# A change to a kernel

A Trainium2 kernel in Tile for eight cores. Each change is traced through the code before it is run; then its result is given, and at the end why.

## The inputs

From the reference program:

~~~python
kernel_name = 'mk_sandwich_d1_jaxref_r8_cba5d4'
~~~

The reference program's inputs, by name, type and shape, before any split over the cores:

~~~text
L0_attn_x: bfloat16 [16, 256, 256]
L0_attn_Wq_w: bfloat16 [256, 256]
L0_attn_Wdkv_w: bfloat16 [64, 256]
L0_attn_Wuk_w: bfloat16 [256, 64]
L0_attn_Wuv_w: bfloat16 [256, 64]
L0_attn_Wo_w: bfloat16 [256, 256]
L0_ffn_router_w: bfloat16 [256, 8]
L0_ffn_gate_up_w: bfloat16 [8, 256, 256]
L0_ffn_down_w: bfloat16 [8, 128, 256]
L0_ffn_shared_gate_w: bfloat16 [256, 128]
L0_ffn_shared_up_w: bfloat16 [256, 128]
L0_ffn_shared_down_w: bfloat16 [128, 256]
~~~

## The kernel

This version passes the check below. Lines that stand in the diff are not repeated here, as marked.

~~~python
import concourse.bass as bass
import concourse.tile as tile
from concourse import mybir
from contextlib import ExitStack
F32 = mybir.dt.float32
F16 = mybir.dt.float16
BF16 = mybir.dt.bfloat16
ACT = mybir.ActivationFunctionType
ALU = mybir.AluOpType
EPS = 1e-5
def input_shard_spec():
    return {"L0_attn_x": (("core_a", "core_b", "hbm"), None, None)}
def kernel(tc, ins, outs):
    nc = tc.nc
    out = outs[0]
    x_d = ins["L0_attn_x"]
    with ExitStack() as es:
        cst = es.enter_context(tc.tile_pool(name="cst", bufs=1))
        wrk = es.enter_context(tc.tile_pool(name="wrk", bufs=2))
        pss = es.enter_context(tc.tile_pool(name="pss", bufs=4, space=bass.MemoryType.PSUM))
        psc = es.enter_context(tc.tile_pool(name="psc", bufs=2, space=bass.MemoryType.PSUM))
        psy = es.enter_context(tc.tile_pool(name="psy", bufs=2, space=bass.MemoryType.PSUM))
        def bank(pool, name, dt=F32):
# ... lines 24 to 47 stand in the diff
        tri = cst.tile([128, 128], F16, name="tri")
        mhalf = cst.tile([128, 1], F32, name="mhalf")
        st_all = cst.tile([128, 16, 9], F32, name="st_all")
        zw = cst.tile([128, 512], F16, name="zw")
        nc.vector.memset(zw[:], 0.0)
        def ident(t):
            nc.vector.memset(t[:], 0.0)
            nc.gpsimd.affine_select(out=t[:], in_=t[:], compare_op=ALU.not_equal, fill=1.0, base=0, pattern=[[-1, 128]], channel_multiplier=1)
        nc.vector.memset(st_all[:], 0.0)
        nc.vector.memset(st_all[:, :, 8:9], 256.0 * EPS)
# ... lines 58 to 270 stand in the diff
~~~

## The check

Each version is built for the chip and then run in the instruction-level simulator with its race detector on. The run must end, and the outputs must be finite and agree with the reference within bounds. A version can fail by a data race, a semaphore race, a deadlock, NaN or inf, wrong values, a read of memory that it has not written, or a refusal by the build. The simulator fills memory that was never written with NaN and refuses most reads of bytes that still belong to an earlier tile. Tile gives a tile its slot at its first write; tiles of one tag take their slots in the order in which the code first writes them, while other ready work may be reordered; a deadlock over slots is found when the kernel is built.

## Change 1, to the kernel above

~~~diff
--- before.py
+++ after.py
@@ -24,24 +24,24 @@
             return pool.tile([128, 512 if dt == F32 else 1024], dt, tag="b", name=name)
         x_sb = cst.tile([128, 4, 256], BF16, name="x_sb")
         xv = x_d[:, :, :].rearrange("s (t p) c -> p (s t) c", p=128)
-        def wload(eng, name, shape, ap):
+        def wload(name, shape, ap):
             t = cst.tile(shape, BF16, name=name)
-            eng.dma_start(out=t[:], in_=ap)
+            nc.sync.dma_start(out=t[:], in_=ap)
             return t
         rows = lambda w: w[:, :].rearrange("(k p) c -> p k c", p=128)
         nc.sync.dma_start(out=x_sb[:, 0:2, :], in_=xv[:, 0:2, :])
-        wq = wload(nc.scalar, "wq", [128, 2, 256], rows(ins["L0_attn_Wq_w"]))
-        wdkv = wload(nc.sync, "wdkv", [64, 256], ins["L0_attn_Wdkv_w"][:, :])
-        wuk = wload(nc.scalar, "wuk", [128, 2, 64], rows(ins["L0_attn_Wuk_w"]))
+        wuk = wload("wuk", [128, 2, 64], rows(ins["L0_attn_Wuk_w"]))
+        wq = wload("wq", [128, 2, 256], rows(ins["L0_attn_Wq_w"]))
+        wdkv = wload("wdkv", [64, 256], ins["L0_attn_Wdkv_w"][:, :])
+        wo = wload("wo", [128, 2, 256], rows(ins["L0_attn_Wo_w"]))
+        wuv = wload("wuv", [128, 2, 64], rows(ins["L0_attn_Wuv_w"]))
         nc.sync.dma_start(out=x_sb[:, 2:4, :], in_=xv[:, 2:4, :])
-        wo = wload(nc.sync, "wo", [128, 2, 256], rows(ins["L0_attn_Wo_w"]))
-        wuv = wload(nc.sync, "wuv", [128, 2, 64], rows(ins["L0_attn_Wuv_w"]))
-        wr = wload(nc.sync, "wr", [128, 2, 8], rows(ins["L0_ffn_router_w"]))
-        wsg = wload(nc.sync, "wsg", [128, 2, 128], rows(ins["L0_ffn_shared_gate_w"]))
-        wsu = wload(nc.sync, "wsu", [128, 2, 128], rows(ins["L0_ffn_shared_up_w"]))
-        wsd = wload(nc.sync, "wsd", [128, 256], ins["L0_ffn_shared_down_w"][:, :])
-        wgu = wload(nc.sync, "wgu", [128, 8, 2, 256], ins["L0_ffn_gate_up_w"][:, :, :].rearrange("e (k p) f -> p e k f", p=128))
-        wdn = wload(nc.sync, "wdn", [128, 8, 256], ins["L0_ffn_down_w"][:, :, :].rearrange("e i d -> i e d"))
+        wr = wload("wr", [128, 2, 8], rows(ins["L0_ffn_router_w"]))
+        wsg = wload("wsg", [128, 2, 128], rows(ins["L0_ffn_shared_gate_w"]))
+        wsu = wload("wsu", [128, 2, 128], rows(ins["L0_ffn_shared_up_w"]))
+        wsd = wload("wsd", [128, 256], ins["L0_ffn_shared_down_w"][:, :])
+        wgu = wload("wgu", [128, 8, 2, 256], ins["L0_ffn_gate_up_w"][:, :, :].rearrange("e (k p) f -> p e k f", p=128))
+        wdn = wload("wdn", [128, 8, 256], ins["L0_ffn_down_w"][:, :, :].rearrange("e i d -> i e d"))
         idb = cst.tile([128, 128], BF16, name="idb")
         idh = cst.tile([128, 128], F16, name="idh")
         idf = cst.tile([128, 128], F32, name="idf")
@@ -58,213 +58,365 @@
         nc.vector.memset(mhalf[:], -0.5)
         ident(idb)
         ident(idh)
-        nc.vector.memset(tri[:], 0.0)
-        nc.gpsimd.affine_select(out=tri[:], in_=tri[:], compare_op=ALU.is_ge, fill=-60000.0, base=0, pattern=[[1, 128]], channel_multiplier=-1)
+        nc.vector.memset(tri[:], 1.0)
+        nc.gpsimd.affine_select(out=tri[:], in_=tri[:], compare_op=ALU.is_ge, fill=0.0, base=0, pattern=[[1, 128]], channel_multiplier=-1)
         ident(idf)
         ke = cst.tile([64, 2, 256], F16, name="ke")
         nc.vector.memset(ke[:], 0.0)
         v_sb = cst.tile([128, 4, 16, 17], F16, name="v_sb")
         nc.gpsimd.memset(v_sb[:, :, :, 16:17], 1.0)
         wps = bank(pss, "warm")
-        for _ in range(6):
+        for _ in range(7):
             nc.tensor.matmul(wps[:], zw[:, 0:128], zw[:], start=True, stop=True)
-        def stats(i, src, name):
+        OPS = []
+        BASE = [0.0]
+        BY = {}
+        def op(name, eng, dur, deps, fn, alloc=None, reads=(), after=(), boost=0.0):
+            o = dict(name=name, eng=eng, dur=dur, deps=list(deps), fn=fn, alloc=alloc, reads=list(reads), after=list(after), boost=boost + BASE[0])
+            OPS.append(o)
+            BY[name] = o
+        C = {}
+        def sb(key, shape, dt, bufs=8):
+            tag = "_".join(w for w in key.split(".") if not w.isdigit())
+            C[key] = wrk.tile(shape, dt, tag=tag, name=tag, bufs=bufs)
+            return C[key]
+        def ps(pool, key, dt=F32):
+            C[key] = bank(pool, key.replace(".", "_"), dt)
+            return C[key]
+        def copy(eng, o, i):
+            return nc.scalar.copy(o, i) if eng == "A" else nc.vector.tensor_copy(o, i)
+        def cd(eng, cols):
+            return 0.07 + cols * (0.00083 if eng == "A" else 0.00104)
+        def pe(n, cols):
+            return n * max(cols / 1900.0, 0.04) + 0.02
+        def stats(tag, i, src, src_dep, reads=(), r_out=None, boost=0.0):
             st = st_all[:, i, :]
-            mv = wrk.tile([128, 2], F32, tag="mv_" + name, name="mv_" + name, bufs=4)
-            nc.vector.bn_stats(st[:, 0:6], src)
-            nc.vector.bn_aggr(mv[:], st)
-            r = wrk.tile([128, 1], F32, tag="r_" + name, name="r_" + name, bufs=4)
-            nc.gpsimd.tensor_tensor(r[:], mv[:, 1:2], mhalf[:], ALU.pow)
-            return mv, r
-        def wT(w, name):
-            ps = bank(pss, name + "_ps", BF16)
-            t = cst.tile([128, 2, 256], BF16, name=name)
+            op(tag + ".bn", "D", 0.335, [src_dep], lambda: nc.vector.bn_stats(st[:, 0:6], src()), reads=reads, boost=boost)
+            op(tag + ".ag", "D", 0.08, [tag + ".bn"], lambda: nc.vector.bn_aggr(sb(tag + ".mv", [128, 2], F32)[:], st), boost=boost)
+            def pw():
+                r = sb(tag + ".r", [128, 1], F32)[:] if r_out is None else r_out()
+                C[tag + ".rr"] = r
+                nc.gpsimd.tensor_tensor(r, C[tag + ".mv"][:, 1:2], mhalf[:], ALU.pow)
+            op(tag + ".pw", "G", 0.51, [tag + ".ag"], pw, boost=boost + 5)
+        ARR = {"x0": 11.05, "wuk": 11.35, "wq": 11.8, "wdkv": 12.1, "wo": 12.5, "wuv": 12.9, "x1": 13.3, "wr": 13.7, "wsh": 15.0, "wgu": 18.2, "wdn": 20}
+        wqT = cst.tile([128, 2, 256], F16, name="wqT")
+        woT = cst.tile([128, 2, 256], BF16, name="woT")
+        mk = cst.tile([128, 2, 2, 256], F16, name="mk")
+        nv = cst.tile([128, 2, 256], F16, name="nv")
+        ve = cst.tile([64, 256], F16, name="ve")
+        xhT = cst.tile([128, 4, 2, 128], F16, name="xhT")
+        qT = cst.tile([128, 4, 2, 128], F16, name="qT")
+        kT = cst.tile([128, 4, 4, 128], F16, name="kT")
+        xc = cst.tile([128, 4, 256], F32, name="xc")
+        def wT(w, t, nm, eng):
+            def f():
+                p = ps(psc, nm + "T.ps", BF16)
+                for k in range(2):
+                    for o in range(2):
+                        nc.tensor.transpose(p[:, k * 256 + o * 128 : k * 256 + o * 128 + 128], w[:, o, k * 128 : (k + 1) * 128], idb[:])
+            op(nm + "T.mm", "P", pe(4, 128), [nm], f, alloc=("psc", nm + "T.ps"))
+            op(nm + "T", eng, cd(eng, 512), [nm + "T.mm"], lambda: copy(eng, t[:], C[nm + "T.ps"][:, 0:512].rearrange("p (k o) -> p k o", k=2)), reads=[nm + "T.ps"])
+        def f_ke():
+            p = ps(pss, "ke.ps")
             for k in range(2):
-                for o in range(2):
-                    nc.tensor.transpose(ps[:, k * 256 + o * 128 : k * 256 + o * 128 + 128], w[:, o, k * 128 : (k + 1) * 128], idb[:])
-            nc.scalar.copy(t[:], ps[:, 0:512].rearrange("p (k o) -> p k o", k=2))
-            return t
-        xhT = cst.tile([128, 2, 512], F16, name="xhT")
-        xc = cst.tile([128, 4, 256], F32, name="xc")
-        mx_ = []
-        def ln1(s):
-            ps = bank(psc, "xhT_ps", F16)
-            for t in range(2):
-                tt = 2 * s + t
-                mv, r = stats(tt, x_sb[:, tt, :], "ln1")
-                mx_.append(mv)
-                xh = wrk.tile([128, 256], F16, tag="xh", name="xh")
-                nc.vector.tensor_scalar(xh[:], x_sb[:, tt, :], mv[:, 0:1], r[:], ALU.subtract, ALU.mult)
+                nc.tensor.matmul(p[0:64, 0:256], wuk[:, k, :], wq[:, k, :], start=(k == 0), stop=(k == 1))
+        def f_kec(e):
+            kv = C["ke.ps"][0:64, 0:256].rearrange("l (h e s) -> l h e s", e=2, s=16)
+            nc.scalar.copy(ke[:, e, :].rearrange("l (h e s) -> l h e s", e=2, s=16)[:, :, e, :], kv[:, :, e, :])
+        op("ke.mm", "P", 0.43, ["wuk", "wq"], f_ke, alloc=("pss", "ke.ps"))
+        for e in range(2):
+            op("ke%d" % e, "A", 0.18, ["ke.mm"], lambda e=e: f_kec(e), reads=["ke.ps"])
+        wT(wq, wqT, "wq", "A")
+        def f_mk(k):
+            nc.tensor.matmul(ps(pss, "mk%d.ps" % k)[:], wdkv[:, k * 128 : (k + 1) * 128], ke[:].rearrange("l e o -> l (e o)"), start=True, stop=True)
+        for k, eng in ((0, "A"), (1, "D")):
+            op("mk%d.mm" % k, "P", 0.4, ["ke0", "ke1", "wdkv"], lambda k=k: f_mk(k), alloc=("pss", "mk%d.ps" % k))
+            op("mk%d" % k, eng, cd(eng, 512), ["mk%d.mm" % k], lambda k=k, eng=eng: copy(eng, mk[:, k], C["mk%d.ps" % k][:].rearrange("p (e o) -> p e o", e=2)), reads=["mk%d.ps" % k])
+        wT(wo, woT, "wo", "A")
+        def f_ve():
+            p = ps(psc, "ve.ps")
+            for k in range(2):
+                nc.tensor.matmul(p[0:64, 0:256], wuv[:, k, :], woT[:, k, :], start=(k == 0), stop=(k == 1))
+        op("ve.mm", "P", pe(2, 256), ["woT", "wuv"], f_ve, alloc=("psc", "ve.ps"))
+        op("ve", "A", 0.28, ["ve.mm"], lambda: nc.scalar.copy(ve[:], C["ve.ps"][0:64, 0:256]), reads=["ve.ps"])
+        def f_nv():
+            p = ps(psc, "nv.ps")
+            for k in range(2):
+                nc.tensor.matmul(p[:, k * 256 : (k + 1) * 256], wdkv[:, k * 128 : (k + 1) * 128], ve[:], start=True, stop=True)
+        op("nv.mm", "P", pe(2, 256), ["ve"], f_nv, alloc=("psc", "nv.ps"))
+        op("nv", "A", 0.48, ["nv.mm"], lambda: nc.scalar.copy(nv[:], C["nv.ps"][:].rearrange("p (k o) -> p k o", k=2)), reads=["nv.ps"])
+        def proj(tt):
+            T = "%d" % tt
+            stats("l1." + T, tt, lambda: x_sb[:, tt, :], "x%d" % (tt // 2))
+            mv = lambda: C["l1." + T + ".mv"]
+            op("xh." + T, "D", 0.256, ["l1." + T + ".pw"], lambda: nc.vector.tensor_scalar(sb("xh." + T, [128, 256], F16)[:], x_sb[:, tt, :], mv()[:, 0:1], C["l1." + T + ".rr"], ALU.subtract, ALU.mult))
+            op("xc." + T, "G", 0.9, ["l1." + T + ".ag"], lambda: nc.gpsimd.tensor_scalar(xc[:, tt, :], x_sb[:, tt, :], mv()[:, 0:1], None, ALU.subtract), after=["l1.1.pw"] if tt < 2 else ["l1.3.pw"])
+            def f_t():
+                p = ps(psc, "xhT.ps." + T, F16)
                 for k in range(2):
-                    nc.tensor.transpose(ps[:, k * 256 + t * 128 : k * 256 + t * 128 + 128], xh[:, k * 128 : (k + 1) * 128], idh[:])
-            nc.vector.tensor_copy(xhT[:, :, s * 256 : (s + 1) * 256], ps[:, 0:512].rearrange("p (k t) -> p k t", k=2))
-            for t in range(2):
-                tt = 2 * s + t
-                nc.gpsimd.tensor_scalar(xc[:, tt, :], x_sb[:, tt, :], mx_[tt][:, 0:1], None, ALU.subtract)
-        ln1(0)
-        wqT = wT(wq, "wqT")
-        wdT = cst.tile([128, 2, 64], BF16, name="wdT")
-        ps = bank(pss, "wdT_ps", BF16)
-        for k in range(2):
-            nc.tensor.transpose(ps[:, k * 64 : k * 64 + 64], wdkv[:, k * 128 : (k + 1) * 128], idb[0:64, 0:64])
-        nc.scalar.copy(wdT[:], ps[:, 0:128].rearrange("p (k o) -> p k o", k=2))
-        ps = bank(pss, "ke_ps")
-        for k in range(2):
-            nc.tensor.matmul(ps[0:64, 0:256], wuk[:, k, :], wq[:, k, :], start=(k == 0), stop=(k == 1))
-        kv = ps[0:64, 0:256].rearrange("l (h e s) -> l h e s", e=2, s=16)
-        for e in range(2):
-            nc.scalar.copy(ke[:, e, :].rearrange("l (h e s) -> l h e s", e=2, s=16)[:, :, e, :], kv[:, :, e, :])
-        ckT = cst.tile([64, 512], F16, name="ckT")
-        qT = cst.tile([128, 2, 512], F16, name="qT")
-        kT = cst.tile([128, 2, 2, 512], F16, name="kT")
-        def proj(s):
-            ts = slice(s * 256, (s + 1) * 256)
-            ps = bank(pss, "ck_ps")
-            for k in range(2):
-                nc.tensor.matmul(ps[0:64, 0:256], wdT[:, k, :], xhT[:, k, ts], start=(k == 0), stop=(k == 1))
-            nc.vector.tensor_copy(ckT[:, ts], ps[0:64, 0:256])
-            ps = bank(pss, "q_ps")
-            for g in range(2):
+                    nc.tensor.transpose(p[:, k * 128 : k * 128 + 128], C["xh." + T][:, k * 128 : (k + 1) * 128], idh[:])
+            op("xhT.mm." + T, "P", pe(2, 128), ["xh." + T], f_t, alloc=("psc", "xhT.ps." + T))
+            op("xhT." + T, "D", 0.2, ["xhT.mm." + T], lambda: nc.vector.tensor_copy(xhT[:, tt], C["xhT.ps." + T][:, 0:256].rearrange("p (k t) -> p k t", k=2)), reads=["xhT.ps." + T])
+            def f_k():
+                p = ps(psy, "k.ps." + T)
+                for eg in range(4):
+                    e, g = eg // 2, eg % 2
+                    for k in range(2):
+                        nc.tensor.matmul(p[:, eg * 128 : (eg + 1) * 128], mk[:, k, e, g * 128 : (g + 1) * 128], xhT[:, tt, k, :], start=(k == 0), stop=(k == 1))
+            def f_q():
+                p = ps(psy, "q.ps." + T)
+                for g in range(2):
+                    for k in range(2):
+                        nc.tensor.matmul(p[:, g * 128 : (g + 1) * 128], wqT[:, k, g * 128 : (g + 1) * 128], xhT[:, tt, k, :], start=(k == 0), stop=(k == 1))
+            def f_v():
+                p = ps(psy, "v.ps." + T)
                 for k in range(2):
-                    nc.tensor.matmul(ps[:, g * 256 : (g + 1) * 256], wqT[:, k, g * 128 : (g + 1) * 128], xhT[:, k, ts], start=(k == 0), stop=(k == 1))
-            nc.scalar.copy(qT[:, :, ts], ps[:].rearrange("p (g t) -> p g t", g=2))
-            for g in range(2):
-                ps = bank(pss, "k_ps")
-                for e in range(2):
-                    nc.tensor.matmul(ps[:, e * 256 : (e + 1) * 256], ke[:, e, g * 128 : (g + 1) * 128], ckT[:, ts], start=True, stop=True)
-                if g == 0:
-                    nc.vector.tensor_copy(kT[:, :, g, ts], ps[:].rearrange("p (e t) -> p e t", e=2))
+                    nc.tensor.matmul(p[:, 0:256], xhT[:, tt, k, :], nv[:, k, :], start=(k == 0), stop=(k == 1))
+            qe = "A" if tt < 2 else "D"
+            op("k.mm." + T, "P", pe(8, 128), ["xhT." + T, "mk0", "mk1"], f_k, alloc=("psy", "k.ps." + T))
+            op("k." + T, "D", 0.6, ["k.mm." + T], lambda: nc.vector.tensor_copy(kT[:, tt], C["k.ps." + T][:].rearrange("p (e t) -> p e t", e=4)), reads=["k.ps." + T])
+            op("q.mm." + T, "P", pe(4, 128), ["xhT." + T, "wqT"], f_q, alloc=("psy", "q.ps." + T))
+            op("q." + T, qe, cd(qe, 256), ["q.mm." + T], lambda: copy(qe, qT[:, tt], C["q.ps." + T][:, 0:256].rearrange("p (g t) -> p g t", g=2)), reads=["q.ps." + T])
+            op("v.mm." + T, "P", pe(2, 256), ["xhT." + T, "nv"], f_v, alloc=("psy", "v.ps." + T))
+            op("v." + T, "D", 0.335, ["v.mm." + T], lambda: nc.vector.tensor_copy(v_sb[:, tt, :, 0:16], C["v.ps." + T][:, 0:256].rearrange("p (h d) -> p h d", d=16)), reads=["v.ps." + T])
+        for tt in range(4):
+            proj(tt)
+        last = {}
+        def attn(tt):
+            s, t = tt // 2, tt % 2
+            def f_s(kb, jp):
+                if jp == 0:
+                    C["p.%d.%d" % (tt, kb)] = wrk.tile([128, 4, 4, 128], F16, tag="p", name="p", bufs=8)
+                b = [ps(pss, "s.ps.%d.%d.%d" % (tt, kb, jp * 2 + jj)) for jj in range(2)]
+                for ge in range(4):
+                    g, e = ge // 2, ge % 2
+                    for jj in range(2):
+                        j = jp * 2 + jj
+                        r = slice(32 * j, 32 * j + 32)
+                        nc.tensor.matmul(
+                            b[jj][:, ge * 128 : ge * 128 + 128], kT[r, 2 * s + kb, e * 2 + g, :], qT[r, tt, g, :],
+                            start=True, stop=True, tile_position=(32 * j, 0), skip_group_check=True,
+                        )
+            def f_e(kb, j):
+                p = C["p.%d.%d" % (tt, kb)][:, j, :, :]
+                last["exp"] = nc.scalar.activation(p, C["s.ps.%d.%d.%d" % (tt, kb, j)][:].rearrange("p (h q) -> p h q", q=128), ACT.Exp, scale=0.25)
+            def f_m(kb, j):
+                p = C["p.%d.%d" % (tt, kb)][:, j, :, :]
+                if j % 2 == 0:
+                    nc.vector.tensor_tensor(p, p, tri[:].unsqueeze(1).broadcast_to([128, 4, 128]), ALU.mult)
                 else:
-                    nc.scalar.copy(kT[:, :, g, ts], ps[:].rearrange("p (e t) -> p e t", e=2))
-        ve = cst.tile([64, 256], F16, name="ve")
-        def vproj(s):
-            ps = bank(psc, "v_ps")
-            for t in range(2):
-                nc.tensor.matmul(ps[:, t * 256 : (t + 1) * 256], ckT[:, s * 256 + t * 128 : s * 256 + t * 128 + 128], ve[:], start=True, stop=True)
-            nc.vector.tensor_copy(v_sb[:, 2 * s : 2 * s + 2, :, 0:16], ps[:].rearrange("p (t h d) -> p t h d", t=2, d=16))
-        proj(0)
-        woT = wT(wo, "woT")
-        ps = bank(pss, "ve_ps")
-        for k in range(2):
-            nc.tensor.matmul(ps[0:64, 0:256], wuv[:, k, :], woT[:, k, :], start=(k == 0), stop=(k == 1))
-        nc.vector.tensor_copy(ve[:], ps[0:64, 0:256])
-        vproj(0)
-        last_exp = [None]
-        def attn(s, t):
-            trib = tri[:].unsqueeze(1).broadcast_to([128, 4, 128])
-            pts = []
+                    nc.gpsimd.affine_select(out=p, in_=p, compare_op=ALU.is_ge, fill=0.0, base=0, pattern=[[0, 4], [1, 128]], channel_multiplier=-1)
+            def f_av(kb, j):
+                if kb == 0 and j == 0:
+                    ps(psy, "y.ps.%d" % tt)
+                yp = C["y.ps.%d" % tt]
+                for ge in range(4):
+                    h = (ge // 2) * 8 + j * 2 + ge % 2
+                    nc.tensor.matmul(yp[:, h * 17 : h * 17 + 17], C["p.%d.%d" % (tt, kb)][:, j, ge, :], v_sb[:, 2 * s + kb, h, :], start=(kb == 0 and j == 0 and ge == 0), stop=(kb == t), skip_group_check=True)
             for kb in range(t + 1):
-                p = wrk.tile([128, 4, 4, 128], F16, tag="p%d" % kb, name="p%d" % kb)
-                pts.append(p)
-                for j in range(4):
-                    ps = bank(pss, "s_ps")
-                    if kb == t:
-                        nc.tensor.matmul(ps[:].rearrange("p (e q) -> p e q", e=4), idh[:], trib, start=True, stop=False, skip_group_check=True)
-                    r = slice(32 * j, 32 * j + 32)
-                    for ge in range(4):
-                        g, e = ge // 2, ge % 2
-                        nc.tensor.matmul(
-                            ps[:, ge * 128 : ge * 128 + 128],
-                            kT[r, e, g, s * 256 + kb * 128 : s * 256 + kb * 128 + 128],
-                            qT[r, g, s * 256 + t * 128 : s * 256 + t * 128 + 128],
-                            start=(kb != t), stop=True, tile_position=(32 * j, 0), skip_group_check=True,
-                        )
-                    last_exp[0] = nc.scalar.activation(p[:, j, :, :], ps[:].rearrange("p (h q) -> p h q", q=128), ACT.Exp, scale=0.25)
-            yp = bank(psy, "y_ps")
-            for h in range(16):
-                g, j, e = h // 8, (h % 8) // 2, h % 2
-                for kb in range(t + 1):
-                    nc.tensor.matmul(yp[:, h * 17 : h * 17 + 17], pts[kb][:, j, g * 2 + e, :], v_sb[:, 2 * s + kb, h, :], start=(kb == 0), stop=(kb == t))
-            return yp
-        wcs, x2s, wTs, pbs = {}, {}, {}, {}
-        def chain(tt, yp):
-            pv = yp[:, 0:272].rearrange("p (h d) -> p h d", d=17)
-            rc = wrk.tile([128, 16, 1], F32, tag="rc", name="rc")
-            nc.vector.reciprocal(rc[:], pv[:, :, 16:17])
-            y = wrk.tile([128, 256], F32, tag="y", name="y")
-            nc.vector.tensor_tensor(y[:].rearrange("p (h d) -> p h d", d=16), pv[:, :, 0:16], rc[:].broadcast_to([128, 16, 16]), ALU.mult)
-            mv, r2 = stats(4 + tt, y[:], "ln2")
-            nc.vector.tensor_scalar(y[:], y[:], mv[:, 0:1], None, ALU.subtract)
-            wc = wrk.tile([128, 256], F32, tag="wc", name="wc", bufs=4)
-            nc.vector.scalar_tensor_tensor(wc[:], y[:], r2[:], xc[:, tt, :], ALU.mult, ALU.add)
-            ps = bank(psc, "wT_ps")
-            for k in range(2):
-                nc.tensor.transpose(ps[:, k * 128 : k * 128 + 128], wc[:, k * 128 : (k + 1) * 128], idf[:])
-            _, r3 = stats(8 + tt, wc[:], "ln3")
-            hi = wrk.tile([128, 256], F16, tag="hi", name="hi", bufs=4)
-            nc.scalar.copy(hi[:], ps[:, 0:256])
-            lo = wrk.tile([128, 256], F16, tag="lo", name="lo")
-            nc.vector.tensor_tensor(lo[:], ps[:, 0:256], hi[:], ALU.subtract)
-            lg = bank(psc, "lg_ps")
-            n = 0
-            for k in range(2):
-                for part in (hi, lo):
-                    nc.tensor.matmul(lg[:, 0:8], part[:, k * 128 : k * 128 + 128], wr[:, k, :], start=(n == 0), stop=(n == 3))
-                    n += 1
-            r3h = wrk.tile([128, 1], F32, tag="r3h", name="r3h")
-            nc.vector.tensor_scalar(r3h[:], r3[:], 0.5, None, ALU.mult)
-            pr = wrk.tile([128, 9], F16, tag="pr", name="pr")
-            nc.vector.tensor_copy(pr[:, 8:9], r3[:])
-            th = wrk.tile([128, 8], F32, tag="th", name="th")
-            nc.scalar.activation(th[:], lg[:, 0:8], ACT.Tanh, scale=r3h[:])
-            mx = wrk.tile([128, 8], F32, tag="mx", name="mx")
-            nc.vector.max(mx[:], lg[:, 0:8])
-            nc.vector.tensor_scalar(th[:], th[:], r3h[:], r3h[:], ALU.mult, ALU.add)
-            nc.vector.scalar_tensor_tensor(pr[:, 0:8], lg[:, 0:8], mx[:, 1:2], th[:], ALU.is_ge, ALU.mult)
-            pb = wrk.tile([128, 9, 128], F16, tag="pb", name="pb", bufs=4)
-            for e0, n in ((8, 1), (0, 4), (4, 4)):
-                ps = bank(psc, "pb_ps")
-                for i in range(n):
-                    nc.tensor.matmul(ps[:, i * 128 : (i + 1) * 128], pr[:, e0 + i : e0 + i + 1].broadcast_to([128, 128]), idh[:], start=True, stop=True)
-                dst, src = pb[:, e0 : e0 + n, :], ps[:, 0 : n * 128].rearrange("p (e t) -> p e t", t=128)
-                if e0 == 4:
-                    nc.vector.tensor_copy(dst, src)
-                else:
-                    nc.scalar.copy(dst, src)
-            x2 = wrk.tile([128, 256], F32, tag="x2", name="x2", bufs=4)
-            nc.gpsimd.tensor_scalar(x2[:], wc[:], mx_[tt][:, 0:1], None, ALU.add)
-            x2s[tt], wTs[tt], pbs[tt] = x2, hi, pb
-        every = cst.tile([128, 4, 8, 256], BF16, name="every")
-        def moe(tt):
-            xs = wrk.tile([128, 9, 2, 128], F16, tag="xs", name="xs")
-            wv = wTs[tt][:].rearrange("p (k t) -> p k t", k=2).unsqueeze(1)
-            for e0, n in ((8, 1), (0, 2), (2, 2), (4, 2), (6, 2)):
-                eng = nc.gpsimd if e0 in (4, 6) else nc.vector
-                eng.tensor_tensor(xs[:, e0 : e0 + n], wv.broadcast_to([128, n, 2, 128]), pbs[tt][:, e0 : e0 + n, :].unsqueeze(2).broadcast_to([128, n, 2, 128]), ALU.mult)
-            o_ps = bank(psy, "o_ps")
-            groups = ((8,), (0, 1), (2, 3), (4, 5), (6, 7))
-            for gi, grp in enumerate(groups):
-                n = len(grp)
-                ps = bank(pss, "gu_ps")
-                for i, e in enumerate(grp):
+                for jp in range(2):
+                    N = "%d.%d.%d" % (tt, kb, jp)
+                    op("s." + N, "P", 0.4, ["k.%d" % (2 * s + kb), "q.%d" % tt], lambda kb=kb, jp=jp: f_s(kb, jp), alloc=("pss", ["s.ps.%d.%d.%d" % (tt, kb, jp * 2 + jj) for jj in range(2)]), after=[last["s"]] if "s" in last else [], boost=20)
+                    last["s"] = "s." + N
+                    for jj in range(2):
+                        j = jp * 2 + jj
+                        M = "%d.%d.%d" % (tt, kb, j)
+                        op("e." + M, "A", 0.48, ["s." + N], lambda kb=kb, j=j: f_e(kb, j), reads=["s.ps." + M], boost=20)
+                        last["e"] = "e." + M
+                        pd = "e." + M
+                        if kb == t:
+                            op("m." + M, "D" if j % 2 == 0 else "G", 0.34 if j % 2 == 0 else 0.58, [pd], lambda kb=kb, j=j: f_m(kb, j), boost=5)
+                            pd = "m." + M
+                        op("av." + M, "P", 0.14, [pd, "v.%d" % (2 * s + kb)], lambda kb=kb, j=j: f_av(kb, j), alloc=("psy", "y.ps.%d" % tt) if kb == 0 and j == 0 else None, after=["av.%d.0.0" % tt] if (kb, j) != (0, 0) else ["v.mm.%d" % min(tt + 1, 3)], boost=5)
+        for tt in range(4):
+            attn(tt)
+        def chain(tt):
+            T = "%d" % tt
+            t = tt % 2
+            pv = lambda: C["y.ps." + T][:, 0:272].rearrange("p (h d) -> p h d", d=17)
+            avs = ["av.%d.%d.%d" % (tt, kb, j) for kb in range(t + 1) for j in range(4)]
+            op("rc." + T, "D", 0.17, avs, lambda: nc.vector.reciprocal(sb("rc." + T, [128, 16, 1], F32)[:], pv()[:, :, 16:17]), reads=["y.ps." + T])
+            op("y." + T, "D", 0.34, ["rc." + T], lambda: nc.vector.tensor_tensor(sb("y." + T, [128, 256], F32)[:].rearrange("p (h d) -> p h d", d=16), pv()[:, :, 0:16], C["rc." + T][:].broadcast_to([128, 16, 16]), ALU.mult), reads=["y.ps." + T])
+            stats("l2." + T, 4 + tt, lambda: C["y." + T][:], "y." + T)
+            op("yc." + T, "D", 0.263, ["l2." + T + ".ag"], lambda: nc.vector.tensor_scalar(C["y." + T][:], C["y." + T][:], C["l2." + T + ".mv"][:, 0:1], None, ALU.subtract))
+            op("wc." + T, "D", 0.4, ["yc." + T, "l2." + T + ".pw", "xc." + T], lambda: nc.vector.scalar_tensor_tensor(sb("wc." + T, [128, 256], F32)[:], C["y." + T][:], C["l2." + T + ".rr"], xc[:, tt, :], ALU.mult, ALU.add))
+            def f_t():
+                p = ps(psc, "wcT.ps." + T)
+                for k in range(2):
+                    nc.tensor.transpose(p[:, k * 128 : k * 128 + 128], C["wc." + T][:, k * 128 : (k + 1) * 128], idf[:])
+            op("wcT." + T, "P", 0.45, ["wc." + T], f_t, alloc=("psc", "wcT.ps." + T))
+            def r_out():
+                return sb("pr." + T, [128, 9], F32)[:, 8:9]
+            stats("l3." + T, 8 + tt, lambda: C["wc." + T][:], "wc." + T, r_out=r_out)
+            op("r3h." + T, "G", 0.1, ["l3." + T + ".pw"], lambda: nc.gpsimd.tensor_scalar(sb("r3h." + T, [128, 1], F32)[:], C["pr." + T][:, 8:9], 0.5, None, ALU.mult))
+            op("hi." + T, "A", 0.27, ["wcT." + T], lambda: nc.scalar.copy(sb("hi." + T, [128, 256], F16)[:], C["wcT.ps." + T][:, 0:256]), reads=["wcT.ps." + T])
+            op("lo." + T, "D", 0.34, ["hi." + T], lambda: nc.vector.tensor_tensor(sb("lo." + T, [128, 256], F16)[:], C["wcT.ps." + T][:, 0:256], C["hi." + T][:], ALU.subtract), reads=["wcT.ps." + T])
+            def f_lg():
+                lg = ps(psc, "lg.ps." + T)
+                n = 0
+                for part in (C["hi." + T], C["lo." + T]):
+                    for k in range(2):
+                        nc.tensor.matmul(lg[:, 0:8], part[:, k * 128 : k * 128 + 128], wr[:, k, :], start=(n == 0), stop=(n == 3))
+                        n += 1
+            op("lg." + T, "P", 0.25, ["hi." + T, "lo." + T, "wr"], f_lg, alloc=("psc", "lg.ps." + T))
+            lg = lambda: C["lg.ps." + T][:, 0:8]
+            op("th." + T, "A", 0.15, ["lg." + T, "r3h." + T], lambda: nc.scalar.activation(sb("th." + T, [128, 8], F32)[:], lg(), ACT.Tanh, scale=C["r3h." + T][:]), reads=["lg.ps." + T])
+            op("mx." + T, "D", 0.07, ["lg." + T], lambda: nc.vector.max(sb("mx." + T, [128, 8], F32)[:], lg()), reads=["lg.ps." + T])
+            op("tg." + T, "D", 0.19, ["th." + T], lambda: nc.vector.tensor_scalar(C["th." + T][:], C["th." + T][:], C["r3h." + T][:], C["r3h." + T][:], ALU.mult, ALU.add))
+            op("pr." + T, "D", 0.14, ["tg." + T, "mx." + T], lambda: nc.vector.scalar_tensor_tensor(C["pr." + T][:, 0:8], lg(), C["mx." + T][:, 1:2], C["th." + T][:], ALU.is_ge, ALU.mult), reads=["lg.ps." + T])
+            def f_dg(e0, n):
+                if e0 == 8:
+                    C["dg." + T] = wrk.tile([128, 9, 128], F16, tag="dg", name="dg", bufs=4)
+                nc.gpsimd.affine_select(out=C["dg." + T][:, e0 : e0 + n, :], in_=C["pr." + T][:, e0 : e0 + n].unsqueeze(2).broadcast_to([128, n, 128]), compare_op=ALU.is_equal, fill=0.0, base=0, pattern=[[0, n], [-1, 128]], channel_multiplier=1)
+            op("dg8." + T, "G", 0.25, ["l3." + T + ".pw"], lambda: f_dg(8, 1))
+            op("dg0." + T, "G", 0.55, ["pr." + T, "dg8." + T], lambda: f_dg(0, 4))
+            op("dg4." + T, "G", 0.55, ["pr." + T, "dg8." + T], lambda: f_dg(4, 4))
+            op("x2." + T, "G", 0.9, ["wc." + T], lambda: nc.gpsimd.tensor_scalar(sb("x2." + T, [128, 256], F32)[:], C["wc." + T][:], C["l1." + T + ".mv"][:, 0:1], None, ALU.add), boost=-9)
+        for tt in range(4):
+            BASE[0] = 4.0 * (3 - tt)
+            chain(tt)
+        groups = ((8,), (0, 1), (2, 3), (4, 5), (6, 7))
+        def moe(tt, gi):
+            grp = groups[gi]
+            n = len(grp)
+            T = "%d" % tt
+            G = "%d.%d" % (tt, gi)
+            def f_gu():
+                hi = C["hi." + T]
+                p = ps(pss, "gu.ps." + G)
+                if gi == 0:
                     for half in range(2):
                         for k in range(2):
-                            w = (wsg, wsu)[half][:, k, :] if e == 8 else wgu[:, e, k, half * 128 : half * 128 + 128]
-                            nc.tensor.matmul(ps[:, (i * 2 + half) * 128 : (i * 2 + half) * 128 + 128], w, xs[:, e, k, :], start=(k == 0), stop=(k == 1))
-                gv = ps[:, 0 : n * 256].rearrange("p (i h t) -> p i h t", h=2, t=128)
-                sl = wrk.tile([128, 2, 128], F16, tag="sl", name="sl", bufs=3)
-                a = nc.scalar.activation(sl[:, 0:n, :], gv[:, :, 0, :], ACT.Silu)
-                tc.add_manual_dep(a.ins, last_exp[0].ins.name, mybir.DependencyInfo(mybir.DependencyClass.NoSync, mybir.DependencyReason.DATA), reason="table")
-                h = wrk.tile([128, 2, 128], F16, tag="h", name="h", bufs=3)
-                nc.vector.tensor_tensor(h[:, 0:n, :], gv[:, :, 1, :], sl[:, 0:n, :], ALU.mult)
+                            nc.tensor.matmul(p[:, half * 128 : half * 128 + 128], hi[:, k * 128 : k * 128 + 128], (wsg, wsu)[half][:, k, :], start=(k == 0), stop=(k == 1))
+                else:
+                    for k in range(2):
+                        nc.tensor.matmul(p[:], hi[:, k * 128 : k * 128 + 128], wgu[:, grp[0] : grp[0] + 2, k, :], start=(k == 0), stop=(k == 1))
+            op("gu." + G, "P", pe(2, 512) if n == 2 else pe(4, 128), ["hi." + T, "wgu"], f_gu, alloc=("pss", "gu.ps." + G), after=["gu.%d.%d" % (tt, gi - 1) if gi else "gu.%d.4" % (tt - 1) if tt else last["s"]])
+            def f_sl(i):
+                if i == 0:
+                    C["sl." + G] = wrk.tile([128, 2, 128], F16, tag="sl", name="sl", bufs=8)
+                e = grp[i]
+                a = nc.scalar.activation(C["sl." + G][:, i, :], C["gu.ps." + G][:, i * 256 : i * 256 + 128], ACT.Silu, scale=C["pr." + T][:, e : e + 1])
+                tc.add_manual_dep(a.ins, last["exp"].ins.name, mybir.DependencyInfo(mybir.DependencyClass.NoSync, mybir.DependencyReason.DATA), reason="table")
+            pd = "l3." + T + ".pw" if gi == 0 else "pr." + T
+            for i in range(n):
+                op("sl%d." % i + G, "A", 0.25, ["gu." + G, pd], lambda i=i: f_sl(i), reads=["gu.ps." + G], after=[last["e"]] + (["sl0." + G] if i else []))
+            def f_h():
+                gv = C["gu.ps." + G][:, 0 : n * 256].rearrange("p (i h t) -> p i h t", h=2, t=128)
+                nc.vector.tensor_tensor(sb("h." + G, [128, 2, 128], F16)[:, 0:n, :], gv[:, :, 1, :], C["sl." + G][:, 0:n, :], ALU.mult)
+            op("h." + G, "D", 0.07 + n * 0.135, ["sl%d." % i + G for i in range(n)], f_h, reads=["gu.ps." + G])
+            def f_hT():
+                p = ps(psc, "hT.ps." + G)
                 for i, e in enumerate(grp):
-                    nc.tensor.matmul(o_ps[:, 0:256], h[:, i, :], wsd[:] if e == 8 else wdn[:, e, :], start=(gi == 0), stop=(e == 7))
-            mv, r = stats(12 + tt, o_ps[:, 0:256], "ln4")
-            oc = wrk.tile([128, 256], F32, tag="oc", name="oc")
-            nc.vector.tensor_scalar(oc[:], o_ps[:, 0:256], mv[:, 0:1], None, ALU.subtract)
-            ob = wrk.tile([128, 256], BF16, tag="ob", name="ob", bufs=4)
-            nc.vector.scalar_tensor_tensor(ob[:], oc[:], r[:], x2s[tt][:], ALU.mult, ALU.add)
-            return ob
+                    nc.tensor.matmul(p[:, i * 128 : i * 128 + 128], C["h." + G][:, i, :], C["dg." + T][:, e, :], start=True, stop=True)
+            op("hT.mm." + G, "P", pe(n, 128), ["h." + G, ["dg8.", "dg0.", "dg0.", "dg4.", "dg4."][gi] + T], f_hT, alloc=("psc", "hT.ps." + G))
+            he = "D" if gi == 2 else "A"
+            def f_hc():
+                copy(he, sb("hT." + G, [128, 2, 128], F16)[:, 0:n, :], C["hT.ps." + G][:, 0 : n * 128].rearrange("p (i t) -> p i t", t=128))
+            op("hT." + G, he, cd(he, n * 128), ["hT.mm." + G], f_hc, reads=["hT.ps." + G])
+            def f_dn():
+                if gi == 0:
+                    ps(psy, "o.ps." + T)
+                for i, e in enumerate(grp):
+                    nc.tensor.matmul(C["o.ps." + T][:, 0:256], C["hT." + G][:, i, :], wsd[:] if e == 8 else wdn[:, e, :], start=(gi == 0), stop=(e == 7))
+            op("dn." + G, "P", pe(n, 256), ["hT." + G, "wdn"], f_dn, alloc=("psy", "o.ps." + T) if gi == 0 else None, after=["dn.%d.%d" % (tt, gi - 1)] if gi else [])
+        for tt in range(4):
+            BASE[0] = 4.0 * (3 - tt)
+            for gi in range(5):
+                moe(tt, gi)
+        every = cst.tile([128, 4, 8, 256], BF16, name="every")
         ov = out[:, :, :].rearrange("(r s) (t p) c -> s t p r c", s=2, p=128)
-        chain(0, attn(0, 0))
-        ln1(1)
-        proj(1)
-        vproj(1)
-        for tt in (1, 2, 3):
-            chain(tt, attn(tt // 2, tt % 2))
+        H = {}
+        def fin(tt):
+            T = "%d" % tt
+            o = lambda: C["o.ps." + T][:, 0:256]
+            stats("l4." + T, 12 + tt, o, "dn.%d.4" % tt, reads=["o.ps." + T])
+            op("oc." + T, "D", 0.39, ["l4." + T + ".ag"], lambda: nc.vector.tensor_scalar(sb("oc." + T, [128, 256], F32)[:], o(), C["l4." + T + ".mv"][:, 0:1], None, ALU.subtract), reads=["o.ps." + T])
+            op("ob." + T, "D", 0.39, ["oc." + T, "l4." + T + ".pw", "x2." + T], lambda: nc.vector.scalar_tensor_tensor(sb("ob." + T, [128, 256], BF16)[:], C["oc." + T][:], C["l4." + T + ".rr"], C["x2." + T][:], ALU.mult, ALU.add))
+            def f_send():
+                cc = H["cc"]
+                inc = cc.remote_dma_broadcast_einops(every[:, tt], C["ob." + T][:], remote_sem=cc.sems[tt], repeat="R p f -> S p R f")
+                cc.wait_inc(cc.sems[tt], inc, acquire=[every[:, tt]])
+                nc.sync.dma_start(out=ov[tt // 2, tt % 2], in_=every[:, tt])
+            op("send." + T, "G", 0.1, ["ob." + T], f_send, boost=50)
+        for tt in range(4):
+            BASE[0] = 4.0 * (3 - tt)
+            fin(tt)
+        def schedule():
+            n = len(OPS)
+            idx = {o["name"]: i for i, o in enumerate(OPS)}
+            readers = {}
+            for o in OPS:
+                for b in o["reads"]:
+                    readers.setdefault(b, []).append(idx[o["name"]])
+            succ = [[] for _ in OPS]
+            for i, o in enumerate(OPS):
+                for d in o["deps"] + o["after"]:
+                    if d in idx:
+                        succ[idx[d]].append(i)
+            tail = [None] * n
+            def longest(i):
+                if tail[i] is None:
+                    tail[i] = OPS[i]["dur"] + 0.1 + max([longest(k) for k in succ[i]], default=0.0)
+                return tail[i]
+            prio = [longest(i) + OPS[i]["boost"] for i in range(n)]
+            end = [None] * n
+            free = {"P": 12.2, "A": 11.0, "D": 10.1, "G": 11.1}
+            rings = {"pss": ([["warm"]], 4), "psc": ([], 2), "psy": ([], 2)}
+            left = set(range(n))
+            order = []
+            def ready(i):
+                o = OPS[i]
+                t = 0.0
+                for d in o["deps"]:
+                    if d in ARR:
+                        t = max(t, ARR[d])
+                        continue
+                    k = idx[d]
+                    if end[k] is None:
+                        return None
+                    t = max(t, end[k] + (0.14 if OPS[k]["eng"] != o["eng"] else 0.05))
+                for d in o["after"]:
+                    if end[idx[d]] is None:
+                        return None
+                    t = max(t, end[idx[d]] - (OPS[idx[d]]["dur"]))
+                if o["alloc"]:
+                    got, size = rings[o["alloc"][0]]
+                    keys = o["alloc"][1] if isinstance(o["alloc"][1], list) else [o["alloc"][1]]
+                    for m in range(len(keys)):
+                        pos = len(got) + m - size
+                        if pos >= len(got):
+                            return None
+                        if pos >= 0:
+                            for rd in readers.get(got[pos] if isinstance(got[pos], str) else "", []):
+                                if end[rd] is None:
+                                    return None
+                                t = max(t, end[rd] + 0.14)
+                return t
+            while left:
+                best = {}
+                for i in left:
+                    t = ready(i)
+                    if t is None:
+                        continue
+                    e = OPS[i]["eng"]
+                    best.setdefault(e, []).append((max(t, free[e]), i))
+                assert best, [OPS[i]["name"] for i in left]
+                e = min(best, key=lambda e: min(best[e])[0])
+                t0 = min(best[e])[0]
+                st, i = max((c for c in best[e] if c[0] <= t0 + 0.12), key=lambda c: prio[c[1]])
+                left.discard(i)
+                end[i] = st + OPS[i]["dur"]
+                free[e] = end[i]
+                if OPS[i]["alloc"]:
+                    k = OPS[i]["alloc"][1]
+                    rings[OPS[i]["alloc"][0]][0].extend(k if isinstance(k, list) else [k])
+                order.append((st, len(order), i))
+            return [(st, OPS[i]) for st, _, i in sorted(order)]
+        plan = schedule()
         with tc.collective(replica_groups=[list(range(8))], shared_outs=[every[:]], sems=4) as ccx:
-            for tt in range(4):
-                ob = moe(tt)
-                inc = ccx.remote_dma_broadcast_einops(every[:, tt], ob[:], remote_sem=ccx.sems[tt], repeat="R p f -> S p R f")
-                ccx.wait_inc(ccx.sems[tt], inc, acquire=[every[:, tt]])
-                nc.sync.dma_start(out=ov[tt // 2, tt % 2], in_=every[:, tt])
+            H["cc"] = ccx
+            ET = mybir.EngineType
+            with tc.manual_schedule(engines={ET.PE, ET.Activation, ET.DVE, ET.Pool}):
+                for _, o in plan:
+                    o["fn"]()
~~~

### Trace

1. The diff, in its order.
   - Weight loads all go to `nc.sync`, reordered: `wuk`, `wq`, `wdkv`, `wo`, `wuv`, second half of `x_sb`, then the rest.
   - `tri` becomes a 1/0 mask instead of 0/-60000; seven warm matmuls instead of six.
   - Work becomes closures in `OPS`, with a Python planner `schedule()`, emitted in planned order under `tc.manual_schedule`.
   - `wdT`/`ckT` are replaced by folded weights `mk` and `nv`; `kT`, `qT`, `xhT` get new layouts.
   - Masking moves after the exponential; `y.ps` accumulates with one start flag per bank.
   - Routing weights go into a diagonal `dg`; `moe` works token-major, then transposes through `dg`.
   - `every` and the send become planned op `send`; pools `pss` 4, `psc` 2, `psy` 2 remain.

2. Loads. Each `wload` writes a whole `cst` tile of its own, and every reader is traced on that tile, so Tile inserts the waits. The `ARR` times only steer the plan; a wrong arrival can make an engine wait longer and changes no declared dependency. Closed.

3. Folded K. `ke.mm` leaves [64,256]; `f_kec` fills the `e` halves of `ke`, already zeroed by the memset. `mk%d.mm` has lhsT `wdkv[:, k*128:...]` [64,128] and rhs `ke` [64,512], giving c by (e,o): 512 fp32, exactly one bank. `f_k` at eg=0 uses `mk[:,k,0,0:128]`, at eg=3 `mk[:,k,1,128:256]`, each with `xhT[:,tt,k,:]` over two k. That equals the old `ke`·`ckT`. Each eg starts only after the previous one finished, so a start that clears the bank's bits harms no open sum. `f_s` reads `kT[r, 2*s+kb, e*2+g, :]`, and eg = e*2+g is what was written. Closed.

4. Folded V. `ve` = wuv·woT as before; `nv` = wdkv slice transposed times `ve`; `f_v` gives tokens by 256. The `p (h d)` copy fills columns 0:16, and column 16 was set to 1.0 by the Pool memset. Closed.

5. Scores and masks. Do two row tiles share a bank? `b[jj]` is one bank per j, and j fixes the row tile at 32*j. The Trainium skill's PSUM page forbids different row tiles in one bank at once; here they have separate banks, and a bank is reused only after its Exp read has released it.
   The mask `tri` keeps 1 where q - key >= 0, else 0; the odd-j Pool select has pattern `[[0,4],[1,128]]` and multiplier -1, the same condition. Could an unmasked Exp reach inf and make inf*0? The scale is 0.25 and the fp16 limit needs a scaled score above 11; k and q come from normalised rows, and the unmasked lower triangle carried the same magnitude before. Unlikely, though the input values are not printed.

6. Accumulation in `y.ps`. `start=(kb == 0 and j == 0 and ge == 0)`. The first matmul clears the bank's bits in all four quadrants; each later head has its own 17 columns, with bits clear, so it overwrites, and kb=1 adds. The PSUM page names this idiom for disjoint columns. Does another `av` precede it? Every other one has `after=["av.%d.0.0"]`, and PE matmuls run in program order. For tt=1, head 0: kb=0 overwrites, kb=1 adds; if kb=1 is issued first for head 2, kb=0 adds instead. Same sum.

7. Chain. `r_out` creates `pr` in fp32 and Pool writes column 8; `r3h`, `th`, `tg`, `pr` follow with declared deps. `th` on ACT and `mx` on DVE read one `lg` bank; Tile serialises different engines on a bank. `lo`, `y`, `pr` and `h` each have one PSUM tensor input. Pool ops `pw`, `xc`, masks, `r3h`, `dg`, `x2` touch SBUF only. Closed by the operands.

8. MoE algebra. The old input was hi*pr, giving silu(pr·g)·(pr·u). The new gate has `scale=C["pr."+T][:, e:e+1]`, up is unscaled, and hT = hᵀ·dg multiplies token t by pr[t]. Same product.
   For gi=1, rhs `wgu[:,0:2,k,:]` is 512 columns with gate at i*256 and up 128 later, matching `p (i h t)`. For gi=0, `half*128` matches with n=1. `dg0` covers experts 0 to 3 and `dg4` covers 4 to 7; the dependency list per gi agrees. `dg` keeps p - col == 0, a diagonal. `o.ps` starts at gi=0 and stops at e=7, with chained `after`.

9. Emission order against names. Each dep gives a start no earlier than its producer's end; each `after` gives a start no earlier than the other's start, with ties broken by planning order. `sorted(order)` thus emits producers first, so every `C[...]` exists. `last["exp"]` is set before any `sl`, which follows `last["e"]` on the same ACT timeline. The closures bind `kb`, `j`, `i` by default arguments or by a per-call scope.

10. PSUM slots. All allocations are on PE, whose planned starts are monotonic, so ring order equals emission order. An allocation at pos = len(got)-size waits for all readers' ends; `"warm"` maps to no readers. `psy` cycle? y.0 waits for v.mm.1 to be issued and y.2 and y.3 for v.mm.3. y.1 may hold one slot while v.1 is pending, and the ring then takes only one more allocation before it waits for y.1's readers; v.mm.1 is likely issued by then, since y.0 waits for it. o.0, once it holds its slot, needs no other `psy` slot. No circular hold appears.

11. SBUF rings that the plan does not model: only `sl`, `h`, `hT` exceed 8 slots (20 tiles each). `sl` is bounded by 4 `gu` banks released by `h`. A ninth `h` must follow the first `hT.mm`. tt=0's `dg` depends on an early `pr`, while all `gu` wait for the last score, and eight further `h` need several microseconds of ACT and DVE work. `hT` likewise waits on `dn`, with tt=0 boosted. This is not proven by a full hand run of the planner, but no inversion is visible. `p` has 6 tiles in 8 slots and `dg` 4 in 4.

12. Space. PSUM is 4+2+2 = 8 banks. In SBUF `p` is 32 KiB, `every` 16 KiB, `wgu` 8 KiB, four fp32 row tags 8 KiB each, `dg` about 9 KiB: far below about 208 KiB.

13. Send. Each tt has its own remote semaphore, `every[:,tt]` and output slice; `wait_inc` precedes the output DMA as before. The plan is the same on all cores, so the sends have one order everywhere. Internals of `manual_schedule` are not shown.

14. No fault was found. The riskiest new access is the `y.ps` accumulation under one start flag, closed by `after=["av.%d.0.0" % tt]` and the disjoint columns. Residual risk is a slot order in the `h`/`hT` rings, or a build rule on the new calls. The forecast is a pass.

Verdict before the run: it passes the check (chance of passing: 80 in 100).

### Result

The version passed the check.

## Why change 1 passed

A near version deadlocked:

~~~text
concourse.bass_interp.DeadlockException: Deadlock detected!
Tile p_437 (needed by I-450, InstActivation from kernel.py::201) is waiting for a slot of tag 'p' (without tag= or offset=, a tile's tag is its name) of pool 'wrk' (bufs=4); all of that tag's slots are held by p_276, p_324, p_365, p_407.
Tile s_ps_3_1_0_465 (needed by I-467, InstMatmult from kernel.py::195) is waiting for a slot of tag 'b' of pool 'pss' (bufs=4); all of that tag's slots are held by s_ps_3_0_0_438, s_ps_3_0_1_439, s_ps_3_0_2_452, s_ps_3_0_3_453.
If the tiles on a line above must be live at the same time, raise bufs= for their tag or give some of them another tag.
[cut]
~~~

From that version to this one (the hunks that bear on the fault; 5 others are left out):

~~~diff
--- before.py
+++ after.py
@@ -186,5 +187,5 @@
             def f_s(kb, jp):
                 if jp == 0:
-                    C["p.%d.%d" % (tt, kb)] = wrk.tile([128, 4, 4, 128], F16, tag="p", name="p", bufs=4)
+                    C["p.%d.%d" % (tt, kb)] = wrk.tile([128, 4, 4, 128], F16, tag="p", name="p", bufs=8)
                 b = [ps(pss, "s.ps.%d.%d.%d" % (tt, kb, jp * 2 + jj)) for jj in range(2)]
                 for ge in range(4):
~~~

The near version broke at the `p` ring. `attn` creates t+1 `p` tiles per tt: 1+2+1+2 = 6. The planner's `rings` hold only `pss`, `psc` and `psy`, so it can place a tile's `av` reads on PE after later score matmuls without charging a wait for a `p` slot; scores carry `boost=20`, `av` only `boost=5`.

With `bufs=8` six tiles never wait for a slot, so that omission is harmless. The near version had `bufs=4`. Its message shows the fifth tile, `p_437`, unable to be first written by the Exp I-450, with four `p` tiles holding all slots. `p_437` is tt=3, kb=0: `f_s` creates it just before `s_ps_3_0_0_438`. That Exp would help free the four `pss` banks held by `s_ps_3_0_*`, and the matmul I-467 needs one for `s_ps_3_1_0_465`. Likely the `av` matmuls that would free the oldest `p` stood behind I-467 on PE in the manual order; the cut message does not name them.

The deciding rule is in the message: a first write waits until a slot of its tag is free. A version that differs only in the `p` count is not shown. The deadlock was found at build, so nothing reached a chip.

The trace in hindsight. The forecast was right. Step 11 decided it: "`p` has 6 tiles in 8 slots" recounts as 1+2+1+2 = 6, and it saw that the plan does not model SBUF rings. It gave the `p` ring only a clause, though, and step 14 ranked `y.ps` as the riskiest access, so the place where the near version died was closed but not weighed. Step 11 left `h` and `hT`, 20 tiles each in 8 slots, to a judgement without a full hand run of the planner; the pass settles that for this plan. Step 5 guessed at score size, and step 13 rested on `manual_schedule` internals that are not printed; the simulator run met no failure in either.

To carry over. When a hand-written planner fixes engine order but models only the PSUM rings, count the tiles of each SBUF tag against its `bufs`. Where the tiles outnumber the slots, check that the reads freeing a slot come before any instruction that ends up waiting on it.
